# A change to a kernel

A Trainium2 kernel in raw Bass. Each change is traced through the code before it is run; then its result is given, and at the end why.

## The inputs

From the reference program:

~~~python
kernel_name = 'mk_seq_postln_d1_jaxref_r4_94fb8f'
~~~

The reference program's inputs, by name, type and shape:

~~~text
L0_attn_x: float32 [4, 1024, 256]
L0_attn_W_attn: float32 [768, 256]
L0_attn_b_attn: float32 [768]
L0_attn_W_proj: float32 [256, 256]
L0_attn_b_proj: float32 [256]
L0_attn_rel_emb: float32 [32, 16]
L0_ffn_gate_w: float32 [2, 256]
L0_ffn_w1: float32 [2, 256, 1024]
L0_ffn_b1: float32 [2, 1024]
L0_ffn_w2: float32 [2, 1024, 256]
L0_ffn_b2: float32 [2, 256]
L0_ffn_sw1: float32 [256, 1024]
L0_ffn_sb1: float32 [1024]
L0_ffn_sw2: float32 [1024, 256]
L0_ffn_sb2: float32 [256]
~~~

## The kernel

This version passes the check below. Parts that the changes do not touch are left out, as marked.

~~~python
from contextlib import ExitStack
import numpy as np
import concourse.bass as bass
# ... lines 4 to 9 stand in the diff
AX = mybir.AxisListType
P = 128
B, T, C = 4, 1024, 256
H, D = 16, 16
HID = 1024
E = 2
KC = C // P
TT = 512
NB = TT // P
TILES = B * T // TT
TPB = T // TT
HC = HID // P
UH = 4
UNITS = H // UH
KB = T // P
BUCKETS = 32
WIN = 2 * P
NPART = 3
STACK = 2 * NPART * D
GUARD = 3
# ... lines 30 to 35 stand in the diff
    for j in range(KB):
        first = P * j - TT * half
        if first <= 0:
            whole.append((j, 0, TT))
        elif first < TT:
            cut.append((j, first, TT - first))
    STEPS += [(half, [(j, q, w, 0)]) for j, q, w in whole]
# ... lines 43 to 46 left out
PAIRS = UH // 2
SLOTS = 3
PBUFS = 8
def near(step):
    half, blocks = step
    out = []
    for j, q, w, col in blocks:
        first = TT * half + q - P * j
        if first < WIN:
            out.append((col, min(w, WIN - first), first))
    return out
NEAR_STEPS = [s for s in range(NSTEP) if near(STEPS[s])]
def bucket_rows():
# ... lines 60 to 62 left out
    with np.errstate(divide="ignore"):
        large = exact + (np.log(rp.astype(np.float32) / np.float32(exact) + np.float32(1e-10))
                         / np.float32(np.log(128 / exact)) * np.float32(BUCKETS - exact)).astype(np.int32)
    bucket = np.where(rp < exact, rp, np.minimum(large, BUCKETS - 1))
    rows = np.zeros((BUCKETS, 3 * P), np.float32)
    rows[bucket, np.arange(3 * P)] += 1
    rows[BUCKETS - 1] -= 1
    return rows
def build(nc, x, w_attn, b_attn, w_proj, b_proj, rel_emb, gate_w, w1, b1, w2, b2, sw1, sb1, sw2, sb2,
          buckets, out):
    with ExitStack() as ctx:
        def sb(name, shape, dt=F32):
            return ctx.enter_context(nc.sbuf_tensor(name, shape, dt))
        def dram(name, shape, dt):
            return nc.dram_tensor(name, shape, dt, kind="Internal").ap()
        x_tiles = x.rearrange("b t c -> (b t) c").rearrange("(n k p) c -> p n k c", k=NB, p=P)
        out_tiles = out.rearrange("b t c -> (b t) c").rearrange("(n k p) c -> p n k c", k=NB, p=P)
        qk_d = dram("qk_d", [B, 2 * KC, NPART, P, T], BF16)
        guard_d = dram("guard_d", [B, GUARD, H, T], BF16)
        ident = sb("ident", [P, P])
        y_t = sb("y_t", [P, KC, B * T])
        wp_hi = sb("wp_hi", [P, KC, C], F32R)
        wp_lo = sb("wp_lo", [P, KC, C], F32R)
        bp_row = sb("bp_row", [P, C])
        slots = ctx.enter_context(nc.psum_tensor("slots", [P, SLOTS, 2, TT], F32))
        o_ps = ctx.enter_context(nc.psum_tensor("o_ps", [P, 2, TT], F32))
# ... lines 89 to 96 stand in the diff
PRODUCTS = [(0, 0), (0, 1), (1, 0)]
def rolled(eng, last, body):
    body(0, False, True)
# ... lines 100 to 106 stand in the diff
        def sb(name, shape, dt=F32):
            return ctx.enter_context(nc.sbuf_tensor(name, shape, dt))
        def sem(name):
            return ctx.enter_context(nc.semaphore(name))
        wq = [sb("wq_hi", [P, KC, 3 * C], F32R), sb("wq_lo", [P, KC, 3 * C], F32R)]
        stage_w = sb("stage_w", [P, 8, C])
        qkb_row = sb("qkb_row", [2 * KC, P]); qkb_perm = sb("qkb_perm", [2 * KC, P])
        qk_bias = sb("qk_bias", [P, 2 * KC])
        bv_row = sb("bv_row", [P, C])
        bkt = sb("bkt", [BUCKETS, 3 * P]); rel = sb("rel", [BUCKETS, H]); by_dist = sb("by_dist", [H, 3 * P])
        zeros = sb("zeros", [P, B * GUARD * H * T // P], BF16)
        x_in = sb("x_in", [P, 2, NB, C])
        xt = [sb("xt_hi", [P, KC, TT], F32R), sb("xt_lo", [P, KC, TT], F32R)]
        NC = 2 * KC
# ... lines 121 to 126 stand in the diff
        bias_ok = sem("bias_ok"); perm_ok = sem("perm_ok"); qkb_ps = sem("qkb_ps"); qkb_ok = sem("qkb_ok")
        wt_ps = sem("wt_ps"); wt_hi = sem("wt_hi"); wt_lo = sem("wt_lo"); guard_out = sem("guard_out")
# ... lines 129 to 135 stand in the diff
            return (wq[0][:, :, P * n:P * n + P] if n < 6 else wp_hi[:, :, P * (n - 6):P * (n - 6) + P])
        def order(ap, n):
            return ap.rearrange("p k (d h) -> p k d h", h=HG) if n < 4 else ap
        def as_kept(n):
            src = slots[:, n % SLOTS, 0, 0:2 * P].rearrange("p (k o) -> p k o", k=KC)
            return src.rearrange("p k (h d) -> p k d h", h=HG) if n < 4 else src
        with nc.Block() as block:
            @block.sync
            def _(sp):
                sp.dma_start(stage_w[:, 0:6, :], w_attn.rearrange("(n p) c -> p n c", p=P)).then_inc(ld_w, 16)
                sp.dma_start(x_in[:, 0], x_tiles[:, 0]).then_inc(x_ld[0], 16)
                sp.dma_start(x_in[:, 1], x_tiles[:, 1]).then_inc(x_ld[1], 16)
# ... lines 148 to 152 left out
                sp.dma_start(bp_row[:, :], b_proj.partition_broadcast(P)).then_inc(ld_small, 16)
                sp.wait_ge(pool_set, 1)
                sp.dma_start(guard_d.rearrange("b g h t -> (b g h t)").rearrange("(p n) -> p n", p=P), zeros[:, :]
                             ).then_inc(guard_out, 16)
                sp.wait_ge(dist_sb, 1)
                sp.dma_start(bias_rows.rearrange("p h x -> h p x"),
                             by_dist[:, :].unsqueeze(1).to_broadcast([H, P, 3 * P])).then_inc(dist_out, 16)
                sp.wait_ge(dist_out, 16)
                skew = bass.AP(bias_rows.tensor, P, [[3 * P * H - 1, P], [3 * P, H], [1, WIN]])
                sp.dma_start(bias_t[:, :, :], skew).then_inc(bias_in, 16)
                def body(b, before, after):
                    for t in range(TPB):
# ... lines 165 to 169 left out
                        for c in range(NC):
                            dst = qk_d[bass.ds(b, 1), c, :, :, TT * t:TT * t + TT].rearrange("o n p t -> p (o n) t")
                            sp.wait_ge(part3, NC * n + c + 1)
                            sp.dma_start(dst, parts[:, t, c]).then_inc(stored[t], 16)
                rolled(sp, B - 1, body)
                for t in range(TPB):
                    sp.wait_ge(stored[t], 16 * NC * B)
                sp.wait_ge(guard_out, 16)
            @block.gpsimd
            def _(pool):
                pool.memset(zeros[:, :], 0.0).then_inc(pool_set, 1)
                pool.memset(ident[:, :], 0.0).then_inc(pool_set, 1)
                pool.wait_ge(pool_set, 2)
                pool.affine_select(out=ident[:, :], in_=ident[:, :], compare_op=ALU.not_equal, fill=1.0, base=0,
                                   pattern=[[-1, P]], channel_multiplier=1).then_inc(ident_ok, 1)
                def body(b, before, after):
                    for t in range(TPB):
                        for c in range(NC):
                            m = NC * (TPB * b + t) + c
                            pool.wait_ge(part1, m + 1)
                            if t or before:
                                pool.wait_ge(part3, m - NC + 1)
                            pool.tensor_tensor(qk_r[:, c], qk_f[:, c], parts[:, t, c, 0], ALU.subtract).then_inc(rem1, 1)
                rolled(pool, B - 1, body)
                pool.wait_ge(bias_in, 16)
                pool.affine_select(out=bias_t[:, :, :], in_=bias_t[:, :, :], compare_op=ALU.is_ge, fill=MASKED,
                                   base=0, pattern=[[0, H], [1, WIN]], channel_multiplier=-1).then_inc(bias_ok, 1)
            @block.scalar
            def _(act):
                for n in range(8):
                    act.wait_ge(wt_ps, n + 1)
                    nc.scalar.activation(order(high_of(n), n), as_kept(n), ACT.Copy).then_inc(wt_hi, 1)
                act.wait_ge(qkb_ok, 2)
                def second(n, c):
                    act.wait_ge(rem1, NC * n + c + 1)
                    nc.scalar.activation(parts[:, second.t, c, 1], qk_r[:, c], ACT.Copy).then_inc(part2, 1)
                def body(b, before, after):
                    for t in range(TPB):
                        n = TPB * b + t
                        second.t = t
                        act.wait_ge(xt_ps, n + 1)
                        if t or before:
                            act.wait_ge(v_ps, n)
                        nc.scalar.activation(xt[0][:, :, :], slots[:, 0], ACT.Copy).then_inc(xt_h, 1)
                        for c in range(NC):
                            m = NC * n + c
                            act.wait_ge(qk_ps, NC // 2 * n + c // 2 + 1)
                            if t or before:
                                act.wait_ge(part3, m - NC + 1)
                            nc.scalar.activation(qk_f[:, c], slots[:, 1 + c // 2, c % 2], ACT.Identity,
                                                 bias=qk_bias[:, c:c + 1],
                                                 scale=float(D) ** -0.5 if c < KC else 1.0).then_inc(qk_ev, 1)
                            act.wait_ge(qk_ev, m + 1)
                            if c == 0 and before:
                                act.wait_ge(stored[t], 16 * NC * b)
                            nc.scalar.activation(parts[:, t, c, 0], qk_f[:, c], ACT.Copy).then_inc(part1, 1)
                            if c:
                                second(n, c - 1)
                        second(n, NC - 1)
                rolled(act, B - 1, body)
            @block.vector
            def _(dve):
                dve.wait_ge(ld_small, 16 * 5)
                dve.tensor_copy(qkb_perm[:, :].rearrange("n (d h) -> n d h", h=HG),
# ... lines 234 to 239 stand in the diff
                dve.tensor_scalar(qk_bias[:, 0:KC], qk_bias[:, 0:KC], float(D) ** -0.5, None, ALU.mult).then_inc(qkb_ok, 1)
                for n in range(8):
# ... lines 242 to 247 stand in the diff
                        dve.wait_ge(xt_h, n + 1)
# ... lines 249 to 254 stand in the diff
                        dve.wait_ge(v_ps, n + 1)
                        dve.tensor_tensor(v_all[:, bass.ds(NB * n, NB), :],
# ... lines 257 to 262 stand in the diff
                pe.matmul(o_ps[0:H, 0, 0:3 * P], rel[:, :], bkt[:, :], start=True, stop=True).then_inc(dist_ps, 1)
                pe.wait_ge(ident_ok, 1)
                pe.wait_ge(perm_ok, 1)
                pe.transpose(o_ps[:, 1, 0:2 * KC], qkb_perm[:, :], ident[0:2 * KC, 0:2 * KC]).then_inc(qkb_ps, 1)
                pe.wait_ge(ld_w, 32)
                for n in range(8):
                    if n >= SLOTS:
                        pe.wait_ge(wt_lo, n - SLOTS + 1)
                    for kc in range(KC):
                        ins = pe.transpose(slots[:, n % SLOTS, 0, P * kc:P * kc + P], stage_w[:, n, P * kc:P * kc + P],
                                           ident[:, :])
                    ins.then_inc(wt_ps, 1)
                pe.wait_ge(wt_lo, 8)
                pe.wait_ge(qkb_ok, 1)
                def turn(n, t):
# ... lines 278 to 292 stand in the diff
                            for i, (a, w) in enumerate(PRODUCTS):
                                for kc in range(KC):
                                    ins = pe.matmul(slots[:, 1 + c // 2, c % 2], wq[w][:, kc, P * c:P * c + P],
                                                    xt[a][:, kc, :], start=(i == 0 and kc == 0),
                                                    stop=(i == 2 and kc == KC - 1))
                            if c % 2:
                                ins.then_inc(qk_ps, 1)
# ... lines 300 to 305 left out
                        if t or before:
                            pe.wait_ge(v_ev, n)
                        for k in range(NB):
                            for i, (a, w) in enumerate(PRODUCTS):
                                for kc in range(KC):
                                    ins = pe.matmul(o_ps[:, k // 2, C * (k % 2):C * (k % 2) + C],
                                                    xt[a][:, kc, P * k:P * k + P], wq[w][:, kc, 2 * C:3 * C],
# ... lines 313 to 318 stand in the diff
            return ctx.enter_context(nc.sbuf_tensor(name, shape, dt))
        def sem(name):
            return ctx.enter_context(nc.semaphore(name))
        v_st = sb("v_st", [P, UNITS, KB, UH, 2 * D])
        q_st = sb("q_st", [P, 2, UH, T], BF16)
        k_st = sb("k_st", [P, 2, UH, T], BF16)
        probs = sb("probs", [P, PBUFS, 2, TT])
        o_sb = sb("o_sb", [P, UNITS, T])
        sums = sb("sums", [UH * UNITS * KB, P])
        rsums = sb("rsums", [UH * UNITS * KB, P])
        rs_row = sb("rs_row", [P, KC, T])
        rsum_d = nc.dram_tensor("rsum_d", [UH, UNITS, T], F32, kind="Internal").ap()
        ones_ok = sem("ones_ok"); kones_ok = sem("kones_ok"); v_in = sem("v_in")
        st_ld = [sem("st_ld0"), sem("st_ld1")]
        s_ps = sem("s_ps"); biased = sem("biased"); exped = sem("exped"); pv_read = sem("pv_read"); o_ev = sem("o_ev")
        y_out = sem("y_out"); sum_in = sem("sum_in"); rsum_ok = sem("rsum_ok"); rs_out = sem("rs_out")
        rs_in = sem("rs_in"); y_norm = sem("y_norm"); passed = sem("passed_b")
# ... lines 336 to 339 left out
        HG = H // KC
        KEEP = 8
        with nc.Block() as block:
            @block.sync
            def _(sp):
                rows = qk_d.rearrange("b c n (d h) t -> b c (n d) h t", h=HG)
                def load_stacks(b, g):
                    buf, h0 = g % 2, UH * (g % 2)
                    q_rows = rows[bass.ds(b, 1), g // 2].rearrange("o r h t -> (o r) h t")
                    k_rows = rows[bass.ds(b, 1), KC + g // 2].rearrange("o r h t -> (o r) h t")
# ... lines 350 to 354 left out
                    to = 0
                    for n in (3, 2, 1):
                        sp.dma_start(k_st[to:to + D * n, buf], k_rows[0:D * n, h0:h0 + UH]).then_inc(st_ld[buf], 16)
# ... lines 358 to 361 left out
                    sp.dma_start(q_st[STACK:KROWS, buf], guards[:, UH * g:UH * g + UH]).then_inc(st_ld[buf], 16)
                def move_outputs(b):
# ... lines 364 to 369 left out
                    for j in range(UH):
                        for g2 in range(2):
                            base = D * (UH * g2 + j)
                            sp.dma_start(y_t[base:base + D, :, bass.ds(dst, T)],
                                         o_sb[32 * j:32 * j + D, g2::2, :]).then_inc(y_out, 16)
# ... lines 375 to 397 left out
            def _(pool):
                pool.memset(k_st[STACK:KROWS], 1.0).then_inc(kones_ok, 1)
                pool.wait_ge(kones_ok, 1)
                pool.sem_inc(kones_ok, 1)
                pool.sem_inc(y_norm, 1)
                def divide(b):
                    pool.wait_ge(rs_in, 16 * KEEP * (b + 1))
                    pool.wait_ge(y_out, 16 * KEEP * (b + 1))
                    y = y_t[:, :, bass.ds(b * T, T)]
                    pool.tensor_tensor(y, y, rs_row[:, :, :], ALU.mult).then_inc(y_norm, 1)
                def body(b, before, after):
                    if before:
                        divide(b - 1)
                rolled(pool, B - 1, body)
                divide(B - 1)
            @block.scalar
            def _(act):
                def body(b, before, after):
                    for g in range(UNITS):
                        for s in range(NSTEP):
                            w = sum(x_[2] for x_ in STEPS[s][1])
                            for pair in range(PAIRS):
                                k = SU * g + PAIRS * s + pair
                                if s in NEAR_STEPS:
                                    act.wait_ge(biased, NEAR_U * (UNITS * b + g) + PAIRS * NEAR_STEPS.index(s) + pair + 1)
                                else:
                                    act.wait_ge(s_ps, SB * b + k + 1)
                                if k >= PBUFS or before:
                                    act.wait_ge(pv_read, SB * b + k - PBUFS + 1)
                                nc.scalar.activation(probs[:, k % PBUFS, :, 0:w], slots[:, k % SLOTS, :, 0:w],
                                                     ACT.Exp).then_inc(exped, 1)
                rolled(act, B - 1, body)
            @block.vector
            def _(dve):
# ... lines 432 to 447 left out
                def body(b, before, after):
                    for g in range(UNITS):
                        for s in range(NSTEP):
                            if s in NEAR_STEPS:
                                for pair in range(PAIRS):
# ... lines 453 to 455 left out
                                    for col, w, first in near(STEPS[s]):
                                        tile = slots[:, k % SLOTS, :, col:col + w]
                                        ins = dve.tensor_tensor(tile, tile, bias_t[:, h0:h0 + 2, first:first + w], ALU.add)
# ... lines 459 to 474 left out
            def _(pe):
                def scores(b, i, first):
# ... lines 477 to 481 left out
                    for pair in range(PAIRS):
# ... lines 483 to 488 left out
                        for h in range(2):
                            j2 = 2 * pair + h
                            for j, q, w, col in blocks:
                                q0 = TT * half + q
                                ins = pe.matmul(slots[:, k % SLOTS, h, col:col + w],
# ... lines 494 to 496 left out
                def outputs(b, i, before):
# ... lines 498 to 500 left out
                    first = s == 0 or STEPS[s - 1][0] != half
# ... lines 502 to 508 left out
                    for i2, (j, q, w, col) in enumerate(blocks):
                        for j2 in range(UH):
                            ins = pe.matmul(o_ps[32 * j2:32 * j2 + 2 * D, half, q:q + w], v_st[:, g, j, j2, :],
# ... lines 512 to 526 left out
def feed_forward(nc, ctx, slots, o_ps, ident, y_t, wp_hi, wp_lo, bp_row, x_tiles, out_tiles,
                 gate_w, w1s, b1s, w2s, b2s):
    def sb(name, shape, dt=F32):
        return ctx.enter_context(nc.sbuf_tensor(name, shape, dt))
    def sem(name):
        return ctx.enter_context(nc.semaphore(name))
# ... lines 533 to 559 left out
    ld_stage = [sem("ld_stage0"), sem("ld_stage1")]
    ld_row = sem("ld_row"); w_hi_ok = sem("w_hi_ok"); w_lo_ok = sem("w_lo_ok"); rb_ok = sem("rb_ok"); rbh_ok = sem("rbh_ok")
    rbl_ok = sem("rbl_ok"); const_ps = sem("const_ps"); const_ok = sem("const_ok")
    x_ld2 = sem("x_ld2"); yh_ok = sem("yh_ok"); yl_ok = sem("yl_ok"); xb_ok = sem("xb_ok"); proj_ps = sem("proj_ps")
    r_ok = sem("r_ok"); st_ok = sem("st_ok"); mv_ok = sem("mv_ok"); sd_ok = sem("sd_ok"); rstd_ok = sem("rstd_ok")
    x1_ok = sem("x1_ok"); xt_ps2 = sem("xt_ps2"); xh_ok = sem("xh_ok"); xl_ok = sem("xl_ok")
    eps_ok = sem("eps_ok"); passed = sem("passed_2"); sum_ok = sem("sum_ok"); mask_ok = sem("mask_ok"); score_ok = sem("score_ok"); m_ok = sem("m_ok"); x1k_ok = sem("x1k_ok"); base_ok = sem("base_ok")
    l1_ps = sem("l1_ps"); hf_ok = sem("hf_ok"); hh_ok = sem("hh_ok"); hl_ok = sem("hl_ok"); l2_done = sem("l2_done")
    acc_ok = sem("acc_ok"); st2_ok = sem("st2_ok"); mv2_ok = sem("mv2_ok"); sd2_ok = sem("sd2_ok")
    rstd2_ok = sem("rstd2_ok"); o_ok = sem("o_ok"); stored = sem("stored")
    NW = M * 4
    l1_bank = [slots[:, 0, 0], slots[:, 0, 1]]
    acc_bank = [slots[:, 2, 0, 0:C], slots[:, 2, 1, 0:C], o_ps[:, 0, 0:C], o_ps[:, 1, 0:C]]
    two_banks = slots[:, 1]
    def piece(n, part):
        m, k = n // 4, n % 4
        if k < 2:
            return (w1_hi, w1_lo)[part][:, m, k, :]
        return (w2_hi, w2_lo)[part][:, m, NB * (k - 2):NB * (k - 2) + NB, :].rearrange("p k c -> p (k c)")
    LAST = TILES - 1
    LN1_AT, T_AT, LN2_AT, PROJ_AT = 11, NQ - 3, 4, 8
    def tiles(eng, body):
        rolled(eng, LAST, body)
    with nc.Block() as block:
        @block.sync
        def _(sp):
            for n in range(NW):
                m, k = n // 4, n % 4
                if n >= 2:
                    sp.wait_ge(w_lo_ok, n - 1)
                if k < 2:
                    sp.dma_start(stage[:, n % 2, :], w1_d[m][P * k:P * k + P, :]).then_inc(ld_stage[n % 2], 16)
                else:
                    src = w2_d[m][TT * (k - 2):TT * (k - 2) + TT, :].rearrange("(k p) c -> p k c", p=P)
                    sp.dma_start(stage[:, n % 2, :].rearrange("p (k c) -> p k c", c=C), src).then_inc(ld_stage[n % 2], 16)
                if n == 1:
                    for i in range(M):
                        sp.dma_start(b1_c[:, i, :], b1_d[i].rearrange("(k p) -> p k", p=P),
                                     allow_slow_non_contiguous=True).then_inc(ld_row, 16)
                        sp.dma_start(b2_r[:, i, :], b2_d[i].partition_broadcast(P)).then_inc(ld_row, 16)
                    for e in range(E):
                        sp.dma_start(gate_r[:, e, :], gate_w[e].partition_broadcast(P)).then_inc(ld_row, 16)
                    sp.dma_start(x_sb[:, :, :], x_tiles[:, 0]).then_inc(x_ld2, 16)
            def load_x(t):
                sp.wait_ge(r_ok, t)
                sp.dma_start(x_sb[:, :, :], at_tile(x_tiles, t)).then_inc(x_ld2, 16)
            def store(t):
                sp.wait_ge(o_ok, NB * (t + 1))
                sp.dma_start(at_tile(out_tiles, t), o_out[:, :, :]).then_inc(stored, 16)
            def body(t, before, after):
                if after:
                    load_x(t + 1)
                if before:
# ... lines 613 to 619 stand in the diff
                pool.wait_ge(x_ld2, 16 * (t + 1))
                pool.tensor_tensor(x_sb[:, :, :], x_sb[:, :, :], bp_row[:, :].unsqueeze(1).to_broadcast([P, NB, C]),
                                   ALU.add).then_inc(xb_ok, 1)
                pool.wait_ge(yh_ok, t + 1)
                pool.tensor_tensor(yl[:, :, :], y_t[:, :, token(t)], yh[:, :, :].bitcast(F32), ALU.subtract).then_inc(yl_ok, 1)
                pool.wait_ge(x1_ok, NB * (t + 1))
                pool.wait_ge(base_ok, NB * t)
                pool.wait_ge(const_ok, 1)
                pool.tensor_tensor(x1k[:, :, :], x1[:, :, :], base0[:, :].unsqueeze(1).to_broadcast([P, NB, C]),
                                   ALU.add).then_inc(x1k_ok, 1)
            prepare(0)
            def body(t, before, after):
                if after:
                    prepare(t + 1)
            tiles(pool, body)
        @block.scalar
        def _(act):
# ... lines 637 to 684 left out
        def _(dve):
# ... lines 686 to 702 left out
            def norm1(t):
# ... lines 704 to 708 left out
                dve.tensor_tensor(x1[:, :, :], two_banks.rearrange("p a (k c) -> p (a k) c", c=C), x_sb[:, :, :],
                                  ALU.add).then_inc(r_ok, 1)
# ... lines 711 to 714 left out
                dve.sem_inc(passed, 1)
# ... lines 716 to 739 left out
            def take_mask(t):
# ... lines 741 to 743 left out
                dve.tensor_scalar(mask[:, 0], of1[:, :], -1.0, 1.0, ALU.mult, ALU.add).then_inc(mask_ok, 1)
                dve.wait_ge(mask_ok, E * (t + 1))
            def low_x1(t):
                dve.wait_ge(xh_ok, t + 1)
                dve.tensor_tensor(xt_lo[:, :, :], two_banks, xt_hi[:, :, :].bitcast(F32), ALU.subtract).then_inc(xl_ok, 1)
            def gather(t, m):
                for k in range(NB):
                    n = NB * M * t + NB * m + k
                    dve.wait_ge(l2_done, NQ * t + HC * (m + 1))
                    if m == 0:
                        dve.wait_ge(base_ok, NB * (t + 1))
                        dve.tensor_tensor(y2[:, k], acc_bank[k], base[:, k], ALU.add).then_inc(acc_ok, 1)
                    else:
                        dve.wait_ge(acc_ok, n - NB + 1)
                        dve.scalar_tensor_tensor(y2[:, k], acc_bank[k], mask[:, m - 1, k:k + 1], y2[:, k], ALU.mult, ALU.add
                                                 ).then_inc(acc_ok, 1)
            def norm2(t):
                dve.wait_ge(acc_ok, NB * M * (t + 1))
                for k in range(NB):
                    dve.bn_stats(stats2[:, k], y2[:, k]).then_inc(st2_ok, 1)
                dve.wait_ge(st2_ok, NB * (t + 1))
                dve.sem_inc(passed, 1)
                for k in range(NB):
                    dve.bn_aggr(mv2[:, k], stats2[:, k]).then_inc(mv2_ok, 1)
            def norm2_end(t):
# ... lines 769 to 775 stand in the diff
            norm1(0)
            norm1_end(0)
            gate(0)
            low_x1(0)
            def body(t, before, after):
                if before:
                    gather(t - 1, M - 1)
                take_mask(t)
                for q in range(NQ):
                    n = NQ * t + q
                    dve.wait_ge(hh_ok, n + 1)
                    dve.tensor_tensor(h_lo[:, q % 3], h_f[:, q % 2], h_hi[:, q % 3].bitcast(F32), ALU.subtract).then_inc(hl_ok, 1)
# ... lines 788 to 806 left out
        def _(pe):
            pe.wait_ge(rbl_ok, 1)
            pe.wait_ge(w_lo_ok, NW)
            for e in range(E):
                for k in range(HC):
                    for i, (a, w) in enumerate(PRODUCTS):
                        ins = pe.matmul(slots[:, 0, e, 0:C],
# ... lines 814 to 816 left out
            ins.then_inc(const_ps, 1)
            def project(t):
# ... lines 819 to 821 left out
                for k in range(NB):
                    for i, (a, w) in enumerate(PRODUCTS):
                        for kc in range(KC):
                            ins = pe.matmul(slots[:, 1, k // 2, C * (k % 2):C * (k % 2) + C],
                                            (yh, yl)[a][:, kc, P * k:P * k + P], (wp_hi, wp_lo)[w][:, kc, :],
                                            start=(i == 0 and kc == 0), stop=(i == 2 and kc == KC - 1))
                ins.then_inc(proj_ps, 1)
            def turn(t):
                pe.wait_ge(x1_ok, NB * (t + 1))
                for kc in range(KC):
                    for k in range(NB):
                        ins = pe.transpose(slots[:, 1, kc, P * k:P * k + P], x1[:, k, P * kc:P * kc + P], ident[:, :])
                ins.then_inc(xt_ps2, 1)
            def hidden(t, q, before):
# ... lines 836 to 841 left out
                for i, (a, w) in enumerate(PRODUCTS):
                    for kc in range(KC):
                        ins = pe.matmul(l1_bank[q % 2], (w1_hi, w1_lo)[w][:, m, kc, P * hc:P * hc + P],
# ... lines 845 to 847 left out
            def output(t, q, before):
# ... lines 849 to 851 left out
                for k in range(NB):
                    if hc == 0 and (m or before):
                        pe.wait_ge(acc_ok, NB * M * t + NB * (m - 1) + k + 1)
                    for i, (a, w) in enumerate(PRODUCTS):
                        ins = pe.matmul(acc_bank[k], (h_hi, h_lo)[a][:, q % 3, P * k:P * k + P],
# ... lines 857 to 893 left out
~~~

## The check

Each version is built for the chip and then run in the instruction-level simulator with its race detector on. The run must end, and the outputs must be finite and agree with the reference within bounds. A version can fail by a data race, a semaphore race, a deadlock, NaN or inf, wrong values, a read of memory that it has not written, or a refusal by the build. The simulator fills memory that was never written with NaN and refuses most reads of bytes that still belong to an earlier tile.

## Change 1, to the kernel above

~~~diff
--- before.py
+++ after.py
@@ -4,6 +4,7 @@
 from concourse import mybir
 F32 = mybir.dt.float32
 F32R = mybir.dt.float32r
+I32 = mybir.dt.int32
 BF16 = mybir.dt.bfloat16
 ALU = mybir.AluOpType
 ACT = mybir.ActivationFunctionType
@@ -30,6 +31,8 @@
 KROWS = STACK + GUARD
 EPS = 1e-5
 MASKED = -1.0e30
+SCORE_LIMIT = 60.0
+NORM_SLACK = 1.05
 STEPS = []
 for half in range(TPB):
     whole, cut = [], []
@@ -89,8 +92,10 @@
         with ExitStack() as held:
             v_all = held.enter_context(nc.sbuf_tensor("v_all", [P, B * KB, C], F32))
             bias_t = held.enter_context(nc.sbuf_tensor("bias_t", [P, H, WIN], F32))
-            project_in(nc, slots, o_ps, ident, wp_hi, wp_lo, bp_row, v_all, bias_t, qk_d, guard_d, x_tiles,
+            wide = held.enter_context(nc.sbuf_tensor("wide", [1, 1], I32))
+            project_in(nc, slots, o_ps, ident, wp_hi, wp_lo, bp_row, v_all, bias_t, wide, qk_d, guard_d, x_tiles,
                        w_attn, b_attn, w_proj, b_proj, rel_emb, buckets)
+            exact_maxima(nc, slots, o_ps, ident, bias_t, wide, qk_d, guard_d)
             attend(nc, slots, o_ps, v_all, bias_t, y_t, qk_d, guard_d)
         feed_forward(nc, ctx, slots, o_ps, ident, y_t, wp_hi, wp_lo, bp_row, x_tiles, out_tiles,
                      gate_w, (sw1, w1), (sb1, b1), (sw2, w2), (sb2, b2))
@@ -100,7 +105,7 @@
     with eng.Fori(1, last) as i:
         body(i, True, True)
     body(last, True, False)
-def project_in(nc, slots, o_ps, ident, wp_hi, wp_lo, bp_row, v_all, bias_t, qk_d, guard_d, x_tiles,
+def project_in(nc, slots, o_ps, ident, wp_hi, wp_lo, bp_row, v_all, bias_t, wide, qk_d, guard_d, x_tiles,
                w_attn, b_attn, w_proj, b_proj, rel_emb, buckets):
     HG = H // KC
     with ExitStack() as ctx:
@@ -121,6 +126,11 @@
         qk_f = sb("qk_f", [P, NC, TT])
         qk_r = sb("qk_r", [P, NC, TT])
         parts = sb("parts", [P, 2, NC, NPART, TT], BF16)
+        member = sb("member", [P, 32], BF16)
+        squares = sb("squares", [P, NC, TT], BF16)
+        top_norm = sb("top_norm", [P, TILES])
+        top = sb("top", [P, 1]); top_bias = sb("top_bias", [H, 1])
+        tops = sb("tops", [1, 8])
         bias_rows = nc.dram_tensor("bias_rows", [P, H, 3 * P], F32, kind="Internal").ap()
         ld_w = sem("ld_w"); ld_small = sem("ld_small"); pool_set = sem("pool_set"); ident_ok = sem("ident_ok")
         dist_ps = sem("dist_ps"); dist_sb = sem("dist_sb"); dist_out = sem("dist_out"); bias_in = sem("bias_in")
@@ -129,7 +139,10 @@
         x_ld = [sem("x_ld0"), sem("x_ld1")]
         xt_ps = sem("xt_ps"); xt_h = sem("xt_h"); xt_l = sem("xt_l"); qk_ps = sem("qk_ps"); qk_ev = sem("qk_ev")
         v_ps = sem("v_ps"); v_ev = sem("v_ev"); part1 = sem("part1"); rem1 = sem("rem1"); part2 = sem("part2")
+        member_ok = sem("member_ok"); sq_ok = sem("sq_ok"); norm_ps = sem("norm_ps"); normed = sem("normed")
+        top_ok = sem("top_ok"); top_ps = sem("top_ps"); wide_ok = sem("wide_ok")
         part3 = sem("part3"); stored = [sem("parts_out0"), sem("parts_out1")]
+        norm_bank = slots[:, 0, 1, :]
         def low_of(n):
             return (wq[1][:, :, P * n:P * n + P] if n < 6 else wp_lo[:, :, P * (n - 6):P * (n - 6) + P])
         def high_of(n):
@@ -234,6 +247,11 @@
                                 qkb_row[:, :].rearrange("n (h d) -> n d h", h=HG)).then_inc(perm_ok, 1)
                 dve.wait_ge(dist_ps, 1)
                 dve.tensor_copy(by_dist[:, :], o_ps[0:H, 0, 0:3 * P]).then_inc(dist_sb, 1)
+                dve.memset(member[:, :], 0.0).then_inc(member_ok, 1)
+                dve.wait_ge(ident_ok, 1)
+                dve.wait_ge(member_ok, 1)
+                dve.tensor_reduce(member[:, 0:HG], ident[:, :].rearrange("p (d h) -> p h d", h=HG), AX.X, ALU.max
+                                  ).then_inc(member_ok, 1)
                 dve.wait_ge(qkb_ps, 1)
                 dve.tensor_copy(qk_bias[:, :], o_ps[:, 1, 0:2 * KC]).then_inc(qkb_ok, 1)
                 dve.wait_ge(qkb_ok, 1)
@@ -242,6 +260,9 @@
                     dve.wait_ge(wt_hi, n + 1)
                     dve.tensor_tensor(order(low_of(n), n), as_kept(n), order(high_of(n), n).bitcast(F32), ALU.subtract
                                       ).then_inc(wt_lo, 1)
+                def take_norms(n):
+                    dve.wait_ge(norm_ps, n + 1)
+                    dve.tensor_reduce(top_norm[:, bass.ds(n, 1)], norm_bank, AX.X, ALU.max).then_inc(normed, 1)
                 def body(b, before, after):
                     for t in range(TPB):
                         n = TPB * b + t
@@ -249,6 +270,13 @@
                         dve.tensor_tensor(xt[1][:, :, :], slots[:, 0], xt[0][:, :, :].bitcast(F32), ALU.subtract
                                           ).then_inc(xt_l, 1)
                         for c in range(NC):
+                            dve.wait_ge(part1, NC * n + c + 1)
+                            if c == 0 and (t or before):
+                                dve.wait_ge(norm_ps, n)
+                            dve.tensor_tensor(squares[:, c], parts[:, t, c, 0], parts[:, t, c, 0], ALU.mult
+                                              ).then_inc(sq_ok, 1)
+                            if c == 0 and (t or before):
+                                take_norms(n - 1)
                             dve.wait_ge(part2, NC * n + c + 1)
                             dve.tensor_tensor(parts[:, t, c, 2], qk_r[:, c], parts[:, t, c, 1], ALU.subtract
                                               ).then_inc(part3, 1)
@@ -257,6 +285,26 @@
                                           o_ps[:, :, :].rearrange("p a (k c) -> p (a k) c", c=C),
                                           bv_row[:, :].unsqueeze(1).to_broadcast([P, NB, C]), ALU.add).then_inc(v_ev, 1)
                 rolled(dve, B - 1, body)
+                take_norms(TILES - 1)
+                dve.wait_ge(normed, TILES)
+                dve.tensor_reduce(top[:, :], top_norm[:, :], AX.X, ALU.max).then_inc(top_ok, 1)
+                dve.tensor_reduce(top_bias[:, :], by_dist[:, :], AX.X, ALU.max, apply_absolute_value=True).then_inc(top_ok, 1)
+                dve.wait_ge(top_ps, 2)
+                dve.tensor_reduce(tops[:, 0:1], slots[0:1, 0, 0, 0:KC * 32], AX.X, ALU.max).then_inc(wide_ok, 1)
+                dve.tensor_reduce(tops[:, 1:2], slots[0:1, 0, 0, KC * 32:2 * KC * 32], AX.X, ALU.max).then_inc(wide_ok, 1)
+                dve.tensor_reduce(tops[:, 2:3], slots[0:1, 0, 1, 0:H], AX.X, ALU.max).then_inc(wide_ok, 1)
+                dve.wait_ge(wide_ok, 3)
+                dve.tensor_scalar(tops[:, 3:4], tops[:, 2:3], -1.0, SCORE_LIMIT, ALU.mult, ALU.add).then_inc(wide_ok, 1)
+                dve.wait_ge(wide_ok, 4)
+                dve.tensor_scalar(tops[:, 4:5], tops[:, 3:4], 0.0, None, ALU.max).then_inc(wide_ok, 1)
+                dve.tensor_scalar(tops[:, 5:6], tops[:, 0:1], tops[:, 1:2], NORM_SLACK, ALU.mult, ALU.mult).then_inc(wide_ok, 1)
+                dve.wait_ge(wide_ok, 6)
+                dve.tensor_tensor(tops[:, 6:7], tops[:, 4:5], tops[:, 4:5], ALU.mult).then_inc(wide_ok, 1)
+                dve.wait_ge(wide_ok, 7)
+                dve.tensor_tensor(tops[:, 7:8], tops[:, 5:6], tops[:, 6:7], ALU.is_le).then_inc(wide_ok, 1)
+                dve.wait_ge(wide_ok, 8)
+                dve.tensor_scalar(wide[:, :], tops[:, 7:8], -1.0, 1.0, ALU.mult, ALU.add).then_inc(wide_ok, 1)
+                dve.wait_ge(wide_ok, 9)
             @block.tensor
             def _(pe):
                 pe.wait_ge(ld_small, 16 * 5)
@@ -278,15 +326,25 @@
                     pe.wait_ge(x_ld[t], 16 * (n // TPB + 1) if isinstance(n, int) else 16 * (turn.b + 1))
                     if not (isinstance(n, int) and n == 0):
                         pe.wait_ge(xt_l, n)
+                    if not (isinstance(n, int) and n <= 1):
+                        pe.wait_ge(normed, n - 1)
                     for kc in range(KC):
                         for k in range(NB):
                             ins = pe.transpose(slots[:, 0, kc, P * k:P * k + P], x_in[:, t, k, P * kc:P * kc + P], ident[:, :])
                     ins.then_inc(xt_ps, 1)
+                def norms(n):
+                    pe.wait_ge(sq_ok, NC * (n + 1))
+                    for c in range(NC):
+                        ins = pe.matmul(norm_bank[32 * c:32 * c + 32], member[:, :], squares[:, c], start=True, stop=True)
+                    ins.then_inc(norm_ps, 1)
+                pe.wait_ge(member_ok, 2)
                 turn(0, 0)
                 def body(b, before, after):
                     for t in range(TPB):
                         n = TPB * b + t
                         pe.wait_ge(xt_l, n + 1)
+                        if t or before:
+                            norms(n - 1)
                         for c in range(NC):
                             if c % 2 == 0 and (t or before):
                                 pe.wait_ge(qk_ev, NC * (n - 1) + c + 2)
@@ -313,6 +371,122 @@
                                                     start=(i == 0 and kc == 0), stop=(i == 2 and kc == KC - 1))
                         ins.then_inc(v_ps, 1)
                 rolled(pe, B - 1, body)
+                norms(TILES - 1)
+                pe.wait_ge(top_ok, 2)
+                pe.transpose(slots[0:1, 0, 0, 0:P], top[:, :], ident[:, :]).then_inc(top_ps, 1)
+                pe.transpose(slots[0:1, 0, 1, 0:H], top_bias[:, :], ident[0:H, 0:H]).then_inc(top_ps, 1)
+def exact_maxima(nc, slots, o_ps, ident, bias_t, wide, qk_d, guard_d):
+    HG = H // KC
+    STEPS_C = HG * KB
+    PARTS_DMAS = 9
+    with ExitStack() as ctx:
+        def sb(name, shape, dt=F32):
+            return ctx.enter_context(nc.sbuf_tensor(name, shape, dt))
+        def sem(name):
+            return ctx.enter_context(nc.semaphore(name))
+        q_all = sb("q_all", [STACK, UH, T], BF16)
+        k_all = sb("k_all", [STACK, UH, T], BF16)
+        bias_q = sb("bias_q", [P, H, WIN])
+        most = sb("most", [P, H * KB])
+        neg = sb("neg", [P, P]); rest = sb("rest", [P, P])
+        neg_parts = sb("neg_parts", [P, GUARD, P], BF16)
+        turned = sem("turned"); bias_q_ok = sem("bias_q_ok"); all_ld = sem("all_ld"); scored = sem("scored")
+        added = sem("added"); maxed = sem("maxed"); most_ps = sem("most_ps"); neg_ok = sem("neg_ok")
+        split = sem("split"); rest_ok = sem("rest_ok"); neg_out = sem("neg_out")
+        with nc.Block() as block:
+            @block.sync
+            def _(sp):
+                rows = qk_d.rearrange("b c n (d h) t -> b c (n d) h t", h=HG)
+                with sp.If(sp.value_load(wide[:, :], min_val=0, max_val=1) != 0):
+                    sp.sem_inc(neg_out, 16 * GUARD)
+                    with sp.Fori(0, B) as b:
+                        with sp.Fori(0, KC) as c:
+                            q_rows = rows[bass.ds(b, 1), bass.ds(c, 1)].rearrange("o e r h t -> (o e r) h t")
+                            k_rows = rows[bass.ds(b, 1), bass.ds(KC + c, 1)].rearrange("o e r h t -> (o e r) h t")
+                            for u in range(HG // UH):
+                                sp.wait_ge(scored, STEPS_C * (KC * b + c) + STEPS_C // 2 * u + 1)
+                                heads = slice(UH * u, UH * u + UH)
+                                to = 0
+                                for n in (3, 2, 1):
+                                    sp.dma_start(k_all[to:to + D * n], k_rows[0:D * n, heads]).then_inc(all_ld, 16)
+                                    to += D * n
+                                for r, part in enumerate((0, 0, 0, 1, 1, 2)):
+                                    sp.dma_start(q_all[D * r:D * r + D], q_rows[D * part:D * part + D, heads]
+                                                 ).then_inc(all_ld, 16)
+                        sp.wait_ge(split, GUARD * (b + 1))
+                        for part in range(GUARD):
+                            sp.dma_start(guard_d[bass.ds(b, 1), part].rearrange("o h (k q) -> (o h k) q", q=P),
+                                         neg_parts[:, part]).then_inc(neg_out, 16)
+                    sp.wait_ge(neg_out, 16 * GUARD * (B + 1))
+            @block.vector
+            def _(dve):
+                with dve.If(dve.value_load(wide[:, :], min_val=0, max_val=1) != 0):
+                    dve.sem_inc(maxed, 2)
+                    dve.sem_inc(neg_ok, 1)
+                    for i in range(H // UH):
+                        dve.wait_ge(turned, i + 1)
+                        dve.tensor_copy(bias_q[:, UH * i:UH * i + UH, :],
+                                        slots[:, i % 2].rearrange("p a (i x) -> p (a i) x", x=WIN)).then_inc(bias_q_ok, 1)
+                    dve.wait_ge(bias_q_ok, H // UH)
+                    with dve.Fori(0, B) as b:
+                        with dve.Fori(0, KC) as c:
+                            for h in range(HG):
+                                for qb in range(KB):
+                                    k = KB * h + qb
+                                    n = STEPS_C * (KC * b + c) + k
+                                    row = slots[:, k % 2].rearrange("p a x -> p (a x)")
+                                    first = P * max(qb - 1, 0)
+                                    width = P * (qb + 1) - first
+                                    dve.wait_ge(scored, n + 2)
+                                    if k == 0:
+                                        dve.wait_ge(neg_ok, b + 1)
+                                    dve.tensor_tensor(row[:, first:first + width], row[:, first:first + width],
+                                                      bias_q[:, bass.ds(c * HG + h, 1), WIN - width:WIN].rearrange("p o x -> p (o x)"),
+                                                      ALU.add).then_inc(added, 1)
+                                    dve.wait_ge(added, n + 1)
+                                    dve.tensor_reduce(most[:, bass.ds(c * STEPS_C + k, 1)], row[:, 0:P * (qb + 1)],
+                                                      AX.X, ALU.max).then_inc(maxed, 1)
+                        dve.wait_ge(most_ps, b + 1)
+                        dve.tensor_scalar(neg[:, :], o_ps[:, 0, 0:P], -1.0, None, ALU.mult).then_inc(neg_ok, 1)
+                        dve.wait_ge(neg_ok, b + 2)
+                        dve.wait_ge(neg_out, 16 * GUARD * (b + 1))
+                        dve.tensor_copy(neg_parts[:, 0], neg[:, :]).then_inc(split, 1)
+                        dve.wait_ge(split, GUARD * b + 1)
+                        dve.tensor_tensor(rest[:, :], neg[:, :], neg_parts[:, 0], ALU.subtract).then_inc(rest_ok, 1)
+                        dve.wait_ge(rest_ok, b + 1)
+                        dve.tensor_copy(neg_parts[:, 1], rest[:, :]).then_inc(split, 1)
+                        dve.wait_ge(split, GUARD * b + 2)
+                        dve.tensor_tensor(neg_parts[:, 2], rest[:, :], neg_parts[:, 1], ALU.subtract).then_inc(split, 1)
+            @block.tensor
+            def _(pe):
+                with pe.If(pe.value_load(wide[:, :], min_val=0, max_val=1) != 0):
+                    pe.sem_inc(scored, 1)
+                    for i in range(H // UH):
+                        if i >= 2:
+                            pe.wait_ge(bias_q_ok, i - 1)
+                        for h in range(UH):
+                            for side in range(2):
+                                col = WIN * (h % 2) + P * (1 - side)
+                                ins = pe.transpose(slots[:, i % 2, h // 2, col:col + P],
+                                                   bias_t[:, UH * i + h, P * side:P * side + P], ident[:, :])
+                        ins.then_inc(turned, 1)
+                    pe.wait_ge(bias_q_ok, H // UH)
+                    with pe.Fori(0, B) as b:
+                        with pe.Fori(0, KC) as c:
+                            for h in range(HG):
+                                if h % UH == 0:
+                                    pe.wait_ge(all_ld, 16 * PARTS_DMAS * (2 * (KC * b + c) + h // UH + 1))
+                                for qb in range(KB):
+                                    k = KB * h + qb
+                                    pe.wait_ge(maxed, STEPS_C * (KC * b + c) + k + 1)
+                                    for a in range(qb // NB + 1):
+                                        w = min(P * (qb + 1) - TT * a, TT)
+                                        ins = pe.matmul(slots[:, k % 2, a, 0:w], q_all[:, h % UH, P * qb:P * qb + P],
+                                                        k_all[:, h % UH, TT * a:TT * a + w], start=True, stop=True)
+                                    ins.then_inc(scored, 1)
+                        pe.wait_ge(maxed, KC * STEPS_C * (b + 1) + 2)
+                        pe.wait_ge(neg_ok, b + 1)
+                        pe.transpose(o_ps[:, 0, 0:P], most[:, :], ident[:, :]).then_inc(most_ps, 1)
 def attend(nc, slots, o_ps, v_all, bias_t, y_t, qk_d, guard_d):
     with ExitStack() as ctx:
         def sb(name, shape, dt=F32):
@@ -613,7 +787,7 @@
                     store(t - 1)
             tiles(sp, body)
             store(LAST)
-            sp.wait_ge(stored, 16 * TILES)
+            sp.wait_ge(stored, 16 * (TILES + 1))
         @block.gpsimd
         def _(pool):
             def prepare(t):
@@ -769,7 +943,7 @@
                 dve.wait_ge(sd2_ok, t + 1)
                 dve.reciprocal(rstd2[:, :], sd2[:, :]).then_inc(rstd2_ok, 1)
                 dve.wait_ge(rstd2_ok, t + 1)
-                dve.wait_ge(stored, 16 * t)
+                dve.wait_ge(stored, 16 * (t + 1))
                 for k in range(NB):
                     dve.tensor_scalar(o_out[:, k], y2[:, k], mv2[:, k, 0:1], rstd2[:, k:k + 1], ALU.subtract, ALU.mult
                                       ).then_inc(o_ok, 1)
~~~

### Trace

1. Hunks in order.
- Lines 4 and 30: `I32`, `SCORE_LIMIT`, `NORM_SLACK`.
- 89: `wide` [1,1] int32 in SBUF, an argument to `project_in`, and a new call `exact_maxima` before `attend`.
- 121, 129: `member`, `squares`, `top_norm`, `top`, `top_bias`, `tops`; seven semaphores; `norm_bank` = `slots[:, 0, 1, :]`.
- 234: DVE fills `member`.
- 242, 249: `take_norms`; DVE writes `squares` between the `part1` and `part2` waits.
- 257: DVE tail reduces to `wide`.
- 278: PE `norms`, a `normed` wait in `turn`.
- 313: PE tail transposes, then all of `exact_maxima`.
- 613: SP's last wait goes from `16 * TILES` to `16 * (TILES + 1)` on `stored`.
- 769: DVE's wait before writing `o_out` goes from `16 * t` to `16 * (t + 1)`.

2. Space in `project_in`. The old total is about 173,648 bytes per partition (v_all 32768, y_t 32768, parts 24576, bias_t 16384, and the rest). The growth is `squares` 4096, `member` 64 and a few dozen more. The sum is near 178,000, under the roughly 208 KiB usable. `exact_maxima` adds q_all and k_all at 8192 each, bias_q 16384 and under 3 KiB of small tiles, after `project_in` has released its own. Space closes.

3. `member`: HG = 8, view `p (d h) -> p h d`, d = 16. The reduce gives 1 where p % 8 == h. It waits `ident_ok` 1 and `member_ok` 1. Columns 8..31 stay 0 from the memset. PE waits `member_ok` 2 before any `norms`. Every byte read is written.

4. Norm bank, trip n = 0: DVE waits `part1` 1, writes `squares[:, 0]`, with no norm wait. Trip n = 1: PE waits `xt_l` 2, so DVE has finished reading `slots[:, 0]`; ScalarE's read is behind `xt_h`, which DVE waited for. Then `norms(0)` waits `sq_ok` 4 and writes `norm_bank[32*c:32*c+32]` for c = 0..3, four different quadrants with start=True. Can one `first_mm` clear another's bits? The zero region is bank × the quadrants written, and each is a single matmul, so no. DVE in trip 1 waits `norm_ps` 1, then reduces to `top_norm` column 0, `normed` 1. `turn(2)` waits `normed` 1 before overwriting the bank. Does PE's `norms(n - 1)` wait on anything DVE holds back? It needs `sq_ok` 4n, all from the previous trip. Last trip 7 uses `norms(6)`, and the tail uses `norms(7)` with `sq_ok` 32. No cycle here.

5. Does `squares` race with the PE read? At c = 0 DVE waits `norm_ps` n, covering all four columns. Does ScalarE overwrite `parts[:, t, c, 0]` early? It waits `part3`, issued by DVE after the square on its in-order queue, and the same slot returns only two tiles later. Closed.

6. The DVE tail waits `normed` 8, then `top_ok` reaches 2; PE transposes [128,1] to `slots[0:1, 0, 0, 0:128]` and `top_bias` to `slots[0:1, 0, 1, 0:16]`. DVE reads 0:64 (q chunks 0,1), 64:128 (k chunks 2,3) and 0:16. All are written. The `wide_ok` chain is waited at 3, 4, 6, 7, 8, 9; each producer precedes its wait. `tops` columns are disjoint. `wide` is written before the block ends.

7. `exact_maxima`, if taken. First trip: `scored` preset 1; SP waits 1, loads 9 DMAs; PE waits `all_ld` 144; k = 0 waits `maxed` 1 (preset 2), `scored` 2; DVE waits `scored` n + 2 = 2. SP for u = 1 waits 64·0 + 32 + 1 = 33, that is, 32 steps done and the first four heads read. Totals: 64 steps per c, `most` 128 columns, PE waits `maxed` 130. DVE waits `neg_out` 48, preset. At b = 0, the `neg_ok` waits are 1 for PE and 2 after the negate. The counts agree. If the branch is not taken, all three engines skip alike, since all load `wide`, and the zeros in `guard_d` stay as before.

8. Now the `stored` waits in `feed_forward`. Increments in printed code: only `sp.dma_start(at_tile(out_tiles, t), o_out[:, :, :]).then_inc(stored, 16)` in `store(t)`, one per tile. The DMA's full increment is 16, so after TILES = 8 stores the count is 128. The last wait becomes 16·9 = 144.

9. Does DVE get past tile 0? In `norm2_end(0)`: `dve.wait_ge(stored, 16 * (t + 1))` needs 16. That comes only from `store(0)`, behind `sp.wait_ge(o_ok, NB * (t + 1))`, needing `o_ok` 4. `o_ok` is incremented by the `tensor_scalar` into `o_out`, placed after DVE's wait. DVE waits for SP and SP waits for DVE.

10. Could a preset of 16 supply the difference? The diff adds none: the hunk offsets at 613 and 769 are both +174, so nothing is inserted between them, and offset +174 already holds after the `attend` header. Lines 533 to 559 and others of `feed_forward` are left out, so an old preset cannot be read off. Yet it would contradict the passing version: with a preset of 16, the old `dve.wait_ge(stored, 16 * t)` at t = 1 would be met before `store(0)` had read `o_out`, a single buffer, and the old last wait of 128 would be met with the last store in flight. The old thresholds fit a count starting at 0. The project-phase list, also called `stored`, holds `parts_out0` and `parts_out1`, local to `project_in`, and is a different object.

11. Weighing. The projection phase and exact pass show ordered accesses and matching counts; their riskiest access, `norm_bank` shared with `xt` transposes, is closed by `pe.wait_ge(normed, n - 1)`. The output phase has a cycle at tile 0, on every schedule and for either value of `wide`: DVE on `stored` 16, SP on `o_ok` 4. Even past it, SP's final wait for 144 would exceed 128. The forecast is a hang; the remaining doubt is a preset in the unseen lines.

Verdict before the run: it deadlocks (chance of passing: 5 in 100).

### Result

The version deadlocked.

~~~text
DeadlockException: Deadlock detected!
simulate(): machine quiescent with 34 timeline(s) still parked — deadlock:
  core 0 I-6717: parked on SemWait { wait: SyncWait { sync_type: semaphore, id: 186, ant_name: Some("x1_ok"), wait_mode: sem_ge_reg, wait_value: None, wait_reg: Some("Pool_tmp_6713") }, receive_overhead_ns: 8 }
  core 0 I-7000: parked on SemWait { wait: SyncWait { sync_type: semaphore, id: 201, ant_name: Some("hl_ok"), wait_mode: sem_ge_reg, wait_value: None, wait_reg: Some("Activation_tmp_6980") }, receive_overhead_ns: 8 }
  core 0 I-7588: parked on SemWait { wait: SyncWait { sync_type: semaphore, id: 209, ant_name: Some("stored"), wait_mode: sem_ge_reg, wait_value: None, wait_reg: Some("DVE_tmp_7585") }, receive_overhead_ns: 7 }
  core 0 I-8699: parked on SemWait { wait: SyncWait { sync_type: semaphore, id: 201, ant_name: Some("hl_ok"), wait_mode: sem_ge_reg, wait_value: None, wait_reg: Some("PE_tmp_8689") }, receive_overhead_ns: 29 }
[cut]
~~~

## Trying a fix

Steps 8 and 9 found it: I-7588, parked on `stored` through `DVE_tmp_7585`, fits the raised wait in `norm2_end`; the waits on `hl_ok` and `x1_ok` are likely downstream. The message is cut. Both raised thresholds need their old counts back, because `store` alone supplies them.

~~~diff
--- before.py
+++ after.py
@@ -788,5 +788,5 @@
             tiles(sp, body)
             store(LAST)
-            sp.wait_ge(stored, 16 * (TILES + 1))
+            sp.wait_ge(stored, 16 * TILES)
         @block.gpsimd
         def _(pool):
@@ -944,5 +944,5 @@
                 dve.reciprocal(rstd2[:, :], sd2[:, :]).then_inc(rstd2_ok, 1)
                 dve.wait_ge(rstd2_ok, t + 1)
-                dve.wait_ge(stored, 16 * (t + 1))
+                dve.wait_ge(stored, 16 * t)
                 for k in range(NB):
                     dve.tensor_scalar(o_out[:, k], y2[:, k], mv2[:, k, 0:1], rstd2[:, k:k + 1], ALU.subtract, ALU.mult
~~~

Tile 0 then needs no store, tile t needs the t stores that have read `o_out`, and the last wait of 128 equals the eight stores. These are the thresholds of the passing version, so no new race comes with them. The run had already entered `feed_forward`, so the norm and maxima phases end. What remains is a race or a wrong value that the hang hid, which is unlikely. Chance of passing: 95 in 100.

The patched version passed the check.

The pass confirms that the old thresholds, 16·t and 128, fit the eight increments of `store`; the patched version was not run on a chip. The patch cures the fault and gives up only the two changed `stored` waits. That `store` alone supplies the count is read from printed lines, with others left out. The two hunks were not tested apart, and the pass does not show which side of the `wide` branch ran.

## Why change 1 failed

A threshold must be reachable by increments that do not themselves stand behind the wait. The rule comes from the code. Before the change, `16 * t` was 0 at tile 0, so `o_out` could be written before any store, and each later tile asked only for stores of earlier tiles. A chip would hang too, by the same arithmetic, and the Trainium skill's page on debugging hangs names unsatisfiable waits as a cause.

The trace in hindsight. Step 9 decided it, with the count of step 8, and both hold. Step 10 could not see the left-out lines (533 to 559 among them) and ruled out an earlier preset from the old thresholds alone. The hang and the pass with those thresholds restored bear that out. The call site of `norm2_end` was also unseen; the register threshold in the message agrees with a call for the previous tile inside the rolled loop. Step 8 also named the last wait, 144 against 128, which would hang by itself even if tile 0 got through; the patch restored that count too, and the patched version showed no further fault. Its pass also agrees with the closures of steps 2 to 7 for the simulated run, except that step 7 was exercised only if the `wide` branch was taken, which is not shown.

To carry over. When a change shifts every threshold on a semaphore by one step, look for the increment that supplies that step and does not itself stand behind the first wait, and count the first trip and the final total with it.
